# A change to a kernel

A Trainium2 kernel in raw Bass. Each change is traced through the code before it is run; then its result is given, and at the end why.

## The inputs

From the reference program:

~~~python
kernel_name = 'mk_perceiver_d2_seqx_r8_5f9300'
~~~

The reference program's inputs, by name, type and shape:

~~~text
x: float32 [2, 128, 256]
ctx_2048: float32 [2, 2048, 256]
L0_xattn_Wq: float32 [256, 256]
L0_xattn_Wk: float32 [256, 256]
L0_xattn_Wv: float32 [256, 256]
L0_attn_w_q: float32 [256, 2048]
L0_attn_b_q: float32 [2048]
L0_attn_w_k: float32 [256, 2048]
L0_attn_b_k: float32 [2048]
L0_attn_w_v: float32 [256, 2048]
L0_attn_b_v: float32 [2048]
L0_attn_w_o: float32 [2048, 256]
L0_attn_b_o: float32 [256]
L0_ffn_w1: float32 [682, 256]
L0_ffn_w3: float32 [682, 256]
L0_ffn_w2: float32 [256, 682]
L1_xattn_decay: float32 []
L1_xattn_W_in: float32 [256, 256]
L1_xattn_b_in: float32 [256]
L1_xattn_W_out: float32 [256, 256]
L1_xattn_b_out: float32 [256]
L1_xattn_gamma: float32 [256]
L1_xattn_beta: float32 [256]
L1_attn_W_mem: float32 [256, 288]
L1_attn_conv_k: float32 [4, 1, 288]
L1_attn_W_q: float32 [256, 512]
L1_attn_theta: float32 [1, 1, 32, 8, 8]
L1_attn_decay_slopes: float32 [28]
L1_attn_anchor_slopes: float32 [4]
L1_attn_score_scale: float32 [32]
L1_attn_W_re: float32 [32, 8, 48]
L1_attn_W_im: float32 [32, 8, 48]
L1_attn_norm_scale: float32 [1, 1, 32, 8]
L1_attn_W_out: float32 [768, 256]
L1_ffn_gate_w: float32 [16, 256]
L1_ffn_expert_gate_up: float32 [16, 352, 256]
L1_ffn_expert_down: float32 [16, 256, 176]
L1_ffn_shared_gate_up: float32 [1408, 256]
L1_ffn_shared_down: float32 [256, 704]
L1_ffn_shared_gate_vec: float32 [1, 256]
~~~

## The kernel

This version passes the check below. Parts that the changes do not touch are left out, as marked.

~~~python
from contextlib import ExitStack
import math
import concourse.bass as bass
from concourse import mybir
F32 = mybir.dt.float32
F16 = mybir.dt.float16
F32R = mybir.dt.float32r
U32 = mybir.dt.uint32
ALU = mybir.AluOpType
ACT = mybir.ActivationFunctionType
AX_X = mybir.AxisListType.X
P = 128
B, L, D = 2, 128, 256
KT = D // P
M = 2048
MB = M // P
NB = B * MB
# ... lines 18 to 23 left out
AH, AD = 16, 128
HID, HT_FFN = 682, 6
FCHUNK = HT_FFN * D // 4
CK, CH, CM = 32, 8, 8
NF = CK * CH * CM
FT = NF // P
# ... lines 30 to 40 left out
def build_program(nc, io):
    ctx = ExitStack()
    with ctx:
        sems = {}
        def sem(name):
            if name not in sems:
                sems[name] = ctx.enter_context(nc.semaphore(name))
            return sems[name]
# ... lines 49 to 70 left out
        mid = sb("mid", [P, AH * D + 3 * HT_FFN * D])
        w_o = mid[:, 0:AH * D].rearrange("p (h n) -> p h n", h=AH)
        w_ffn = mid[:, AH * D:].rearrange("p (w n) -> p w n", w=3)
        w_cm = mid[:, 0:KT * CONV * 288].rearrange("p (k w n) -> p k w n", k=KT, w=CONV)
        w_down = mid[:, 0:DT * D].rearrange("p (t n) -> p t n", t=DT)
        b_qkv = sb("b_qkv", [P, 3, AH])
        b_o = sb("b_o", [P, D])
        w_in = sb("w_in", [P, KT, D])
        w_out1 = sb("w_out1", [P, KT, D])
        b_in = sb("b_in", [P, KT])
# ... lines 81 to 85 left out
        w_ri = sb("w_ri", [P, 2, FT, 96])
        w_nrm = sb("w_nrm", [P, FT])
# ... lines 88 to 117 left out
        qT_x = w_ri[:].rearrange("p c t n -> p (c t n)")[:, 0:1024].bitcast(F16).rearrange(
# ... lines 119 to 122 left out
        w_abs = big[:, 12288:12288 + HT_FFN * D]
        fsc = sb("fsc", [P, 12])
        w_tern = [big[:, 12288 + w * 768:12288 + (w + 1) * 768].bitcast(F16) for w in range(2)] + [
            w_ffn[:, 0, 0:768].bitcast(F16)]
# ... lines 127 to 131 left out
        gsum = sb("gsum", [P, 1])
# ... lines 133 to 135 left out
        bg = sb("bg", [P, KT])
# ... lines 137 to 139 left out
        qkv_loads = [("w_attn", w_qkv[:, n, k], io[f"w_{c}"][:, k]) for n, c in enumerate("qkv") for k in range(KT)]
        loads = qkv_loads + [
            ("w_attn", w_o[:, 0:8], io["w_o"][:, 0:8]), ("w_attn", w_o[:, 8:16], io["w_o"][:, 8:16]),
            ("w_attn", b_qkv[:], io["b_qkv"]), ("w_attn", b_o[:], io["b_o"]),
            ("w_attn", mask[:], io["mask"]),
            ("w_ffn", w_ffn[:, 0], io["w_ffn"][:, 0]), ("w_ffn", w_ffn[:, 1], io["w_ffn"][:, 1]),
            ("w_ffn", w_ffn[:, 2], io["w_ffn"][:, 2]),
            ("w_sum", w_in[:], io["w_in"]), ("w_sum", w_out1[:], io["w_out1"]),
            ("w_sum", b_in[:], io["b_in"]), ("w_sum", vecs[:], io["vecs"]),
            ("w_phase", w_mem[:], io["w_mem"]), ("w_phase", w_conv[:], io["w_conv"]),
            ("w_phase", w_nrm[:], io["w_nrm"]), ("w_phase", small[:, 0:3], io["small"]),
# ... lines 151 to 153 left out
        loaded = {}
        for name, _, _ in loads:
            loaded[name] = loaded.get(name, 0) + 16
# ... lines 157 to 160 left out
        def _(sp):
# ... lines 162 to 170 left out
            for m in range(CTX_SLOTS, NB):
                sp.wait_ge(sem("ctx_weighted"), m - CTX_SLOTS + 1)
# ... lines 173 to 176 left out
            sp.wait_ge(sem("ctx_weighted"), NB)
            sp.wait_ge(sem("geo_summed"), 4)
            sp.dma_start(w_q4[:], io["w_q4"]).then_inc(sem("late_loaded"), 16)
            sp.wait_ge(sem("scores_done"), 2 * NB)
            sp.dma_start(w_ri[:], io["w_ri"]).then_inc(sem("w_ri_loaded"), 16)
# ... lines 182 to 184 left out
            sp.wait_ge(sem("qk_projected"), AH)
            sp.wait_ge(sem("v_projected"), AH // 2)
# ... lines 187 to 190 left out
            sp.wait_ge(sem("state_ready"), FT)
# ... lines 192 to 199 left out
        qk_half = halves[:, 1024:3072].rearrange("p (s c w k n) -> p s c w k n", s=2, c=2, w=2, k=KT)
        wv_half = halves[:, 3072:4096].rearrange("p (c k n) -> p c k n", c=2, k=KT)
# ... lines 202 to 207 left out
        oT_at = cut(4608, AH * 256).rearrange("p (h n) -> p h n", h=AH)
# ... lines 209 to 249 left out
        def layer_norm(dve, k, add=None, src=x, normed=True, apart=False):
            def normalise(b):
                dve.wait_ge(sem("ln_rstd"), B * k + b + 1)
                nc.vector.tensor_scalar(xn[:, b], src[:, b], mv[:, b, 0:1], rstd[:, b:b + 1], ALU.subtract,
                                        ALU.mult).then_inc(sem("ln_normed"), 1)
# ... lines 255 to 265 left out
        def ln_copy(dve, n, bank):
            dve.wait_ge(sem("ln_transposed"), n + 1)
            nc.vector.tensor_copy(xnT[:, :, :, 3:], ps[:, bank].rearrange("p (k b l) -> p k b l", k=KT, b=B)
                                  ).then_inc(sem("xnT_ready"), 1)
        def split_x(dve, half, bank, name):
# ... lines 271 to 274 left out
            nc.vector.tensor_tensor(half[:, 1], t, high, ALU.subtract).then_inc(sem(name + "_low"), 1)
# ... lines 276 to 298 left out
        def step(dve, ins):
            steps[0] += 1
            ins.then_inc(sem("dve_step"), 1)
            dve.wait_ge(sem("dve_step"), steps[0])
        def tensor_attention(pe):
            T = nc.tensor
            ln_transpose(pe, LN_OF["attn"], 7)
            pe.wait_ge(sem("w_attn"), loaded["w_attn"])
            def project_values(g):
                pe.wait_ge(sem("wv_low"), g + 1)
                if g:
                    pe.wait_ge(sem("v_copied"), g)
                for b in range(B):
                    for n, (c, d) in enumerate(HALF_PRODUCTS):
                        for kt in range(KT):
                            ins = T.matmul(ps[:, 2, b * 256:b * 256 + 256], xa_half[:, c, kt, b * P:b * P + P],
                                           wv_half[:, d, kt], start=(n + kt == 0), stop=(n == 2 and kt == KT - 1))
                ins.then_inc(sem("v_projected"), 1)
            for i in range(AH + 4):
                if i < AH:
                    if i >= 2:
                        pe.wait_ge(sem("qk_taken"), 2 * (i - 1))
                    pe.wait_ge(sem("qk_low"), i + 1)
                    for w in range(2):
                        for n, (c, d) in enumerate(HALF_PRODUCTS):
                            if i == w == 0 and n != 1:
                                pe.wait_ge(sem(("xa_high", None, "xa_low")[n]), 1)
                            for kt in range(KT):
                                ins = T.matmul(ps[:, i % 2, w * 256:w * 256 + 256], qk_half[:, i % 2, c, w, kt],
                                               xa_half[:, d, kt], start=(n + kt == 0), stop=(n == 2 and kt == KT - 1))
                    ins.then_inc(sem("qk_projected"), 1)
                if i < AH and i % 2 == 0:
                    project_values(i // 2)
                h = i - 1
                if 0 <= h < AH:
                    pe.wait_ge(sem("qk_taken"), 2 * (h + 1))
                    if h:
                        pe.wait_ge(sem("s_masked"), h)
                    for b in range(B):
                        ins = T.matmul(ps[:, 3, b * P:b * P + P], qT[:, h % 2, b * P:b * P + P],
                                       kT2[:, h % 2, b * P:b * P + P], start=True, stop=True)
                    ins.then_inc(sem("s_scored"), 1)
                h = i - 2
                if 0 <= h < AH:
                    pe.wait_ge(sem("p_normed"), h + 1)
                    if h:
                        pe.wait_ge(sem("pT_taken"), h)
                    for b in range(B):
                        ins = T.transpose(ps[:, 4, b * P:b * P + P], p_at[:, h % 2, b], id32[:])
                    ins.then_inc(sem("p_turned"), 1)
                h = i - 3
                if 0 <= h < AH:
                    pe.wait_ge(sem("pT_taken"), h + 1)
                    pe.wait_ge(sem("v_copied"), h // 2 + 1)
                    if h:
                        pe.wait_ge(sem("o_taken"), h)
                    for b in range(B):
                        ins = T.matmul(ps[:, 5, b * P:b * P + P], v_at[:, (h // 2) % 4, b, (h % 2) * AD:(h % 2 + 1) * AD],
                                       pT_at[:, h % 2, b], start=True, stop=True)
                    ins.then_inc(sem("o_summed"), 1)
                if i == 3:
                    pe.wait_ge(sem("u_ready"), 2)
                    for et in range(KT):
                        for kt in range(KT):
                            ins = T.matmul(ps[:, 6, et * B:et * B + B], w_in[:, kt, et * P:(et + 1) * P], usum[:, kt],
                                         start=(kt == 0), stop=(kt == KT - 1))
# ... lines 365 to 371 stand in the diff
                    for b in range(B):
                        for kt in range(KT):
                            ins = T.matmul(ps[:, 2, b * D:(b + 1) * D], smb[:, kt, b], w_out1[:, kt], start=(kt == 0),
                                           stop=(kt == KT - 1))
                    ins.then_inc(sem("summary_ready"), 1)
                h = i - 4
                if h == 0:
                    pe.wait_ge(sem("state_read"), 1)
                if 0 <= h < AH:
                    output_head(pe, h)
        def output_head(pe, h):
            pe.wait_ge(sem("o_taken"), h + 1)
            for b in range(B):
                ins = nc.tensor.matmul(ps[:, 6 + b, 0:D], oT_at[:, h, b * P:b * P + P], w_o[:, h],
                                       start=(h == 0), stop=(h == AH - 1))
                if h == AH - 1:
                    ins.then_inc(sem("attn_out"), 1)
        def head_weights(i):
            return w_qkv[:, 0:2, :, i * AD:(i + 1) * AD]
        def head_high(act, i):
            if i >= 2:
                act.wait_ge(sem("qk_projected"), i - 1)
            for w in range(2):
                nc.scalar.copy(qk_half[:, i % 2, 0, w], head_weights(i)[:, w]).then_inc(sem("qk_high"), 1)
        def value_weights(g):
            return w_qkv[:, 2, :, g * 256:(g + 1) * 256]
        def values_high(act, g):
            if g:
                act.wait_ge(sem("v_projected"), g)
            nc.scalar.copy(wv_half[:, 0], value_weights(g)).then_inc(sem("wv_high"), 1)
        def pool_attention(pool):
            def head_low(i):
                pool.wait_ge(sem("qk_high"), 2 * (i + 1))
                for w in range(2):
                    ins = nc.gpsimd.tensor_tensor(qk_half[:, i % 2, 1, w], head_weights(i)[:, w],
                                                  qk_half[:, i % 2, 0, w].bitcast(F32), ALU.subtract)
                ins.then_inc(sem("qk_low"), 1)
            def values_low(g):
# ... lines 410 to 418 stand in the diff
                    values_low(i // 2 + 1)
        def scalar_attention(act):
# ... lines 421 to 441 stand in the diff
                    act.wait_ge(sem("o_summed"), 2 * g - 6)
                nc.scalar.copy(v_at[:, g % 4].rearrange("p b n -> p (b n)"), ps[:, 2]).then_inc(sem("v_copied"), 1)
            for i in range(AH + 2):
                if i < AH and i % 2 == 0:
                    take_values(i // 2)
                h = i - 1
                if 0 <= h < AH:
                    act.wait_ge(sem("s_negmax"), h + 1)
                    if h >= 2:
                        act.wait_ge(sem("p_turned"), h - 1)
                    for b in range(B):
                        nc.scalar.activation(p_at[:, h % 2, b], s_at[:, h % 2, b], ACT.Exp,
                                             bias=st_at[:, h % 2, 0, b:b + 1],
                                             accum_out=st_at[:, h % 2, 1, b:b + 1]).then_inc(sem("p_exp"), 1)
                h = i - 2
                if 0 <= h < AH:
                    act.wait_ge(sem("p_turned"), h + 1)
                    if h >= 2:
                        act.wait_ge(sem("o_summed"), h - 1)
                    nc.scalar.copy(pT_at[:, h % 2], ps[:, 4, 0:256].rearrange("p (b n) -> p b n", b=B)
                                   ).then_inc(sem("pT_taken"), 1)
                if i + 2 < AH:
                    head_high(act, i + 2)
                    if i % 2 == 0:
                        values_high(act, i // 2 + 1)
        def vector_attention(dve, add_previous):
            V = nc.vector
            layer_norm(dve, LN_OF["attn"], add_previous, apart=True)
            dve.wait_ge(sem("ln_transposed"), 2)
            split_x(dve, xa_half, 7, "xa")
            dve.wait_ge(sem("w_sum"), loaded["w_sum"])
            dve.wait_ge(sem("w_attn"), loaded["w_attn"])
            def ternary(w, s):
                n = slice(s * FCHUNK, (s + 1) * FCHUNK)
                if w + s:
                    dve.wait_ge(sem("ffn_ternary"), 4 * w + s)
                step(dve, V.tensor_scalar(below, w_ffn[:, w, n], fsc[:, w + 9:w + 10], None, ALU.is_lt))
                V.scalar_tensor_tensor(w_tern[w][:, n], w_ffn[:, w, n], fsc[:, w + 6:w + 7], below, ALU.is_gt,
                                       ALU.subtract).then_inc(sem("ffn_ternary"), 1)
            for i in range(AH + 3):
                h = i - 2
                if 0 <= h < AH:
                    dve.wait_ge(sem("p_exp"), 2 * (h + 1))
                    step(dve, V.reciprocal(st_at[:, h % 2, 2], st_at[:, h % 2, 1]))
                    V.tensor_tensor(p_at[:, h % 2], p_at[:, h % 2],
                                    st_at[:, h % 2, 2, :, None].to_broadcast([P, B, L]), ALU.mult
                                    ).then_inc(sem("p_normed"), 1)
                if i < AH:
                    dve.wait_ge(sem("qk_projected"), i + 1)
                    if i >= 2:
                        dve.wait_ge(sem("s_scored"), i - 1)
                    V.tensor_scalar(qT[:, i % 2], ps[:, i % 2, 0:256], b_qkv[:, 0, i:i + 1], AD ** -0.5, ALU.add,
                                    ALU.mult).then_inc(sem("qk_taken"), 1)
                    V.tensor_scalar(kT2[:, i % 2], ps[:, i % 2, 256:512], b_qkv[:, 1, i:i + 1], None, ALU.add
                                    ).then_inc(sem("qk_taken"), 1)
                h = i - 1
                if 0 <= h < AH:
                    dve.wait_ge(sem("s_scored"), h + 1)
                    if h >= 2:
                        dve.wait_ge(sem("p_exp"), 2 * (h - 1))
                    V.tensor_tensor(s_at[:, h % 2], ps[:, 3, 0:256].rearrange("p (b n) -> p b n", b=B),
                                    mask[:, None, :].to_broadcast([P, B, L]), ALU.add).then_inc(sem("s_masked"), 1)
                    dve.wait_ge(sem("s_masked"), h + 1)
                    V.tensor_reduce(st_at[:, h % 2, 0], s_at[:, h % 2], AX_X, ALU.max, negate=True
                                    ).then_inc(sem("s_negmax"), 1)
                h = i - 3
                if 0 <= h < AH:
                    dve.wait_ge(sem("o_summed"), h + 1)
                    V.tensor_scalar(oT_at[:, h], ps[:, 5, 0:256], b_qkv[:, 2, h:h + 1], None, ALU.add
                                    ).then_inc(sem("o_taken"), 1)
                if i == 1:
                    dve.wait_ge(sem("ctx_weighted"), NB)
                    dve.wait_ge(sem("geo_summed"), 4)
                    V.tensor_reduce(gsum[:], gsums[:], AX_X, ALU.add).then_inc(sem("u_ready"), 1)
                    V.tensor_reduce(usum[:].rearrange("p k b -> p b k"), uacc[:], AX_X, ALU.add).then_inc(sem("u_ready"), 1)
                if i == 3:
                    dve.wait_ge(sem("state_summed"), 1)
# ... lines 519 to 541 stand in the diff
                                              vecs[:, 0:1, :].to_broadcast([P, B, D]), ALU.add))
            def add(b):
                dve.wait_ge(sem("attn_out"), b + 1)
                step(dve, V.tensor_tensor(x[:, b], x[:, b], ps[:, 6 + b, 0:D], ALU.add))
            return add
        def tensor_ffn(pe):
            T = nc.tensor
            ln_transpose(pe, LN_OF["ffn"], 0)
            pe.wait_ge(sem("ffn_ternary"), 12)
            for j in range(HT_FFN + 2):
                if j < HT_FFN:
                    if j >= 4:
                        pe.wait_ge(sem("g_ready"), j - 3)
                    for w in range(2):
                        for n, (c, kt) in enumerate((c, kt) for c in range(2) for kt in range(KT)):
                            if j == w == kt == 0:
                                pe.wait_ge(sem(("xf_high", "xf_low")[c]), 1)
                            i = T.matmul(ps[:, 1 + j % 4, w * 256:w * 256 + 256],
                                         w_tern[w][:, kt * HT_FFN * P + j * P:kt * HT_FFN * P + (j + 1) * P],
                                         xf_half[:, c, kt], start=(n == 0), stop=(n == 2 * KT - 1))
                    i.then_inc(sem("h_projected"), 1)
                t = j - 2
                if t >= 0:
                    pe.wait_ge(sem("g_split"), t + 1)
                    pe.wait_ge(sem("w2_ready"), 1)
                    for b in range(B):
                        for c in range(2):
                            i = T.matmul(ps[:, 5 + b, 0:D], g_half[:, t % 4, c, b * P:b * P + P],
                                         w2_tern[:, t * D:(t + 1) * D], start=(t + c == 0), stop=(t == HT_FFN - 1 and c == 1))
                    i.then_inc(sem("g_used"), 1)
        def scalar_ffn(act):
            ln_rstd(act, LN_OF["ffn"])
            nc.scalar.preload_act_table_set("silu_and_others")
            act.wait_ge(sem("qk_projected"), AH)
            act.wait_ge(sem("ffn_ternary"), 12)
            nc.scalar.copy(w2_tern, w_tern[2]).then_inc(sem("w2_ready"), 1)
            for j in range(HT_FFN + 1):
                if j < HT_FFN:
                    act.wait_ge(sem("h_projected"), j + 1)
                    if j >= 2:
                        act.wait_ge(sem("g_ready"), j - 1)
                    nc.scalar.activation(silu_f[:, j % 2], ps[:, 1 + j % 4, 0:256], ACT.Silu, scale=fsc[:, 3:4]
                                         ).then_inc(sem("h_gated"), 1)
                t = j - 1
                if t >= 0:
                    act.wait_ge(sem("g_ready"), t + 1)
# ... lines 588 to 590 left out
        def vector_ffn(dve, add_previous):
# ... lines 592 to 595 left out
            for j in range(HT_FFN + 1):
                if j < HT_FFN:
                    dve.wait_ge(sem("h_gated"), j + 1)
                    V.scalar_tensor_tensor(gT[:, j], ps[:, 1 + j % 4, 256:512], fsc[:, 4:5], silu_f[:, j % 2], ALU.mult,
                                           ALU.mult).then_inc(sem("g_ready"), 1)
                t = j - 1
                if t >= 0:
                    dve.wait_ge(sem("g_high"), t + 1)
                    V.tensor_tensor(g_half[:, t % 4, 1], gT[:, t], g_half[:, t % 4, 0].bitcast(F32), ALU.subtract
                                    ).then_inc(sem("g_split"), 1)
            dve.wait_ge(sem("g_used"), HT_FFN)
            def add(b):
                step(dve, V.scalar_tensor_tensor(x[:, b], ps[:, 5 + b, 0:D], fsc[:, 5:6], x[:, b], ALU.mult, ALU.add))
            return add
        def vector_summary(dve, add_previous):
# ... lines 611 to 616 left out
            def add(b):
                step(dve, V.scalar_tensor_tensor(xn[:, b], xn[:, b], mv[:, b, 0:1], vecs[:, 1], ALU.subtract, ALU.mult))
                dve.wait_ge(sem("ln_rstd"), B * LN_OF["summary2"] + b + 1)
                dve.wait_ge(sem("beta_added"), b + 1)
                step(dve, V.scalar_tensor_tensor(x[:, b], xn[:, b], rstd[:, b:b + 1], x[:, b], ALU.mult, ALU.add))
# ... lines 622 to 626 left out
        def tensor_phase(pe):
            T = nc.tensor
            ln_transpose(pe, LN_OF["phase"], 0)
            pe.wait_ge(sem("xnT_ready"), 2)
# ... lines 631 to 648 left out
            pe.wait_ge(sem("w_ri_ready"), 2)
# ... lines 650 to 655 left out
            for j in range(FT + 2):
                if j < FT:
# ... lines 658 to 675 left out
                if t >= 0:
# ... lines 677 to 684 left out
                    for b in range(B):
                        for c in range(2):
                            i = T.matmul(ps[:, 3 + 2 * (kq % 2) + b, jj * 96:jj * 96 + 96],
                                         pa[:, t % 3, c, 0, b * P:b * P + P], w_ri[:, 1 - c, t], start=(c == 0), stop=(c == 1))
                    i.then_inc(sem("y_summed"), 1)
                if j == FT - 1:
# ... lines 691 to 704 left out
            pe.wait_ge(sem("state_used"), FT)
# ... lines 706 to 708 left out
        def vector_phase(dve, add_previous):
# ... lines 710 to 712 left out
            def turn(kq, b):
                return V.scalar_tensor_tensor(turns[:, kq % 2, b].rearrange("p (k m) -> p k m", m=CM),
                                              kv_z[:, b, kq * 64:kq * 64 + 64, None].to_broadcast([P, 64, CM]),
                                              1.0 / TWO_PI,
                                              theta[:, kq * 512:kq * 512 + 512].rearrange("p (k m) -> p k m", m=CM),
                                              ALU.mult, ALU.mult)
            def nearest(kq, b=slice(0, B)):
                s = kq % 2
                return V.tensor_scalar(frac[s][:, b], turns[:, s, b], ROUND_MAGIC, ROUND_MAGIC, ALU.add, ALU.subtract)
            def fraction(kq, b=slice(0, B)):
                s = kq % 2
                return V.tensor_tensor(frac[s][:, b], turns[:, s, b], frac[s][:, b], ALU.subtract)
            def scale_y(kq, b):
# ... lines 726 to 728 left out
                V.tensor_tensor(ysc[:, kq % 2, b], ps[:, 3 + 2 * (kq % 2) + b, 0:384].rearrange("p (k n) -> p k n", n=SW),
                                iden[:, b, kq * 8:kq * 8 + 8, None].to_broadcast([P, 8, SW]), ALU.mult
# ... lines 731 to 743 left out
            step(dve, V.tensor_tensor(pw[:], kv_z[:, :, 256:288], small[:, 1:2, :].to_broadcast([P, B, 32]), ALU.mult))
            step(dve, V.tensor_scalar(pw[:], pw[:], 20.0, -20.0, ALU.min, ALU.max))
            V.tensor_tensor(pw[:], pw[:], logw[:, 5:6, :].to_broadcast([P, B, 32]), ALU.add).then_inc(sem("logp_ready"), 1)
# ... lines 747 to 750 left out
            for b in range(B):
                for u in range(2):
                    i = V.tensor_scalar(tri_w[:, 0, 0, b, u], tri[:], pw[:, b, u:u + 1], None, ALU.mult)
# ... lines 754 to 759 left out
            for j in range(FT):
# ... lines 761 to 766 left out
                V.tensor_tensor(pa[:, j % 3].rearrange("p c h n -> p c (h n)"),
                                ps[:, 1 + j % 2][:, None, :].to_broadcast([P, 2, 512]), query_pairs(kq), ALU.mult
# ... lines 769 to 788 left out
            for b in range(B):
                V.tensor_tensor(yv[:, b, 576:768].rearrange("p (k n) -> p k n", n=24), ysc[:, 1, b, :, 0:24], ysg[1][:, b],
                                ALU.mult).then_inc(sem("last_y_gated"), 1)
# ... lines 792 to 796 left out
        def scalar_phase(act):
# ... lines 798 to 800 left out
            def waves(kq):
# ... lines 802 to 809 left out
                nc.scalar.activation(turns[:, s], frac[s], ACT.Abs).then_inc(sem("abs_ready"), 1)
# ... lines 811 to 850 left out
        def pool_phase(pool):
            G = nc.gpsimd
            def gate_y(kq):
                pool.wait_ge(sem("y_silu"), kq + 1)
                for b in range(B):
                    G.tensor_tensor(yv[:, b, kq * 192:kq * 192 + 192].rearrange("p (k n) -> p k n", n=24),
                                    ysc[:, kq % 2, b, :, 0:24], ysg[kq % 2][:, b], ALU.mult).then_inc(sem("y_gated"), 1)
            for j in range(FT):
                kq, jj = j // 4, j % 4
                pool.wait_ge(sem("state_used"), j + 1)
                G.tensor_tensor(pa[:, j % 3, :, 0], pa[:, j % 3, :, 0], pa[:, j % 3, :, 1], ALU.add
                                ).then_inc(sem("out_summed"), 1)
                if jj == 2 and kq < 2:
                    pool.wait_ge(sem("nearest_ready"), kq + 1)
                    G.tensor_tensor(frac[kq % 2], turns[:, kq % 2], frac[kq % 2], ALU.subtract
# ... lines 866 to 879 left out
        def tensor_experts(pe):
            T = nc.tensor
            ln_transpose(pe, LN_OF["moe"], 0)
            pe.wait_ge(sem("xnT_ready"), 3)
            pe.wait_ge(sem("w_moe"), loaded["w_moe"])
# ... lines 885 to 946 left out
        def pool_experts(pool):
            for u in range(UNITS):
                pool.wait_ge(sem("gu_high"), u + 1)
                nc.gpsimd.tensor_tensor(gu_half[:, u % 2, 1], unit_weights(u),
                                        gu_half[:, u % 2, 0].bitcast(F32), ALU.subtract).then_inc(sem("gu_low"), 1)
# ... lines 952 to 989 left out
        def vector_experts(dve, add_previous):
# ... lines 991 to 996 left out
            dve.wait_ge(sem("logits_taken"), 1)
            step(dve, V.tensor_reduce(lmax, lg[:, :, 0:16], AX_X, ALU.max))
            V.tensor_tensor(ex[:, :, 0:16], lg[:, :, 0:16], lmax[:, :, None].to_broadcast([P, B, 16]), ALU.subtract
                            ).then_inc(sem("lg_shifted"), 1)
            dve.wait_ge(sem("shared_exp"), 1)
            step(dve, V.tensor_scalar(ex[:, :, 16:17], ex[:, :, 16:17], 1.0, None, ALU.add))
            step(dve, V.reciprocal(ex[:, :, 16:17], ex[:, :, 16:17]))
            step(dve, V.tensor_copy(cw[:, :, E:UNITS], ex[:, :, 16:17].to_broadcast([P, B, SHARED])))
            def rank(b):
                step(dve, V.max(top[:, b], ex[:, b, 0:16]))
                step(dve, V.max_index(topi[:, b], top[:, b], ex[:, b, 0:16]))
            for k in range(B * UNITS):
                u, b = ORDER[k // B], k % B
                dve.wait_ge(sem("g_gated"), k + 1)
                V.scalar_tensor_tensor(H[:, b, u * EI:(u + 1) * EI], ps[:, 2 + k % 4, EI:2 * EI], cw[:, b, u:u + 1],
                                       esg[:, k % 4], ALU.mult, ALU.mult).then_inc(sem("h_ready"), 1)
                if k == 0:
                    dve.wait_ge(sem("routes_exp"), 1)
                    rank(0)
                if k == 1:
                    rank(1)
                if k == 2:
                    step(dve, V.tensor_copy(topf, topi))
                    step(dve, V.tensor_tensor(eq, iota[:, None, None, :].to_broadcast([P, B, TOPK, E]),
                                              topf[:, :, 0:TOPK, None].to_broadcast([P, B, TOPK, E]), ALU.is_equal))
                if k == 3:
                    step(dve, V.tensor_reduce(msk, eq.rearrange("p b k n -> p b n k"), AX_X, ALU.add))
                    step(dve, V.tensor_tensor(msk, msk, ex[:, :, 0:16], ALU.mult))
                if k == 4:
                    step(dve, V.tensor_reduce(cws, msk, AX_X, ALU.add))
                    step(dve, V.reciprocal(cws, cws))
                if k == 5:
                    step(dve, V.tensor_tensor(cw[:, :, 0:E], msk, cws[:, :, None].to_broadcast([P, B, E]), ALU.mult))
            for b in range(B):
                dve.wait_ge(sem("downed"), B * (DT // 2 - 1) + b + 1)
                V.tensor_tensor(x[:, b], x[:, b], ps[:, b, 0:D], ALU.add).then_inc(sem("x_final"), 1)
        def tensor_rest(pe):
            for part in (tensor_attention, tensor_ffn, tensor_phase, tensor_experts):
                part(pe)
        def scalar_rest(act):
            for part in (scalar_attention, scalar_ffn, scalar_summary, scalar_phase, scalar_experts):
                part(act)
        def vector_rest(dve, add_context):
            add = add_context
            for part in (vector_attention, vector_ffn, vector_summary, vector_phase, vector_experts):
                add = part(dve, add)
        def pool_rest(pool):
# ... lines 1044 to 1053 stand in the diff
                for w in range(CONV):
                    G.tensor_tensor(w_cm[:, kt, w], w_mem[:, kt], w_conv[:, w], ALU.mult).then_inc(sem("w_cm_ready"), 1)
# ... lines 1056 to 1061 stand in the diff
        def _(dve):
            V = nc.vector
            V.memset(ones[:], 1.0).then_inc(sem("ones_set"), 1)
            V.memset(zer, 0.0).then_inc(sem("zeros_set"), 1)
            V.memset(xnT[:, :, :, 0:3], 0.0)
            V.memset(v_sb, 0.0).then_inc(sem("v_cleared"), 1)
            dve.wait_ge(sem("v_cleared"), 1)
            V.memset(v_sb[:, :, :, 8:9], 1.0)
            V.memset(v_sb[:, :, :, 33:34], 1.0)
            dve.wait_ge(sem("x_loaded"), 32)
            layer_norm(dve, LN_OF["xattn"])
            ln_copy(dve, 0, 0)
            def decay_rate():
                dve.wait_ge(sem("decay_exp"), 1)
                step(dve, V.tensor_scalar(dec[:, 1:2], dec[:, 0:1], 1.0, None, ALU.add))
                step(dve, V.reciprocal(dec[:, 2:3], dec[:, 1:2]))
            def decay_weights(t):
                first = geo[:, t * P - 1:t * P] if t else 0.0
                V.tensor_tensor_scan(geo[:, t * P:(t + 1) * P], dec[:, 2:3].to_broadcast([P, P]),
                                     ones[:, 0:1].to_broadcast([P, P]), first, ALU.mult, ALU.add
                                     ).then_inc(sem("geo_ready"), 1)
                dve.wait_ge(sem("geo_ready"), t + 1)
            def mean_squares_q(b):
                dve.wait_ge(sem("q_squared"), b + 1)
                V.tensor_reduce(qms[:, b], qsq[:, b].rearrange("p (h d) -> p h d", d=XD), AX_X, ALU.add
                                ).then_inc(sem("q_meansq"), 1)
            def norm_q(b):
                dve.wait_ge(sem("q_rstd"), b + 1)
                step(dve, V.tensor_tensor(xn[:, b].rearrange("p (h d) -> p h d", d=XD),
                                          qraw[:, b].rearrange("p (h d) -> p h d", d=XD),
                                          qrs[:, b, :, None].to_broadcast([P, XH, XD]), ALU.mult))
            def pack_q(b):
                qn = xn[:, b]
                pack = qpack[:, b].rearrange("p (h s r d) -> p h s r d", s=2, r=2, d=XD)
                qn3 = qn.rearrange("p (h d) -> p h d", d=XD)
                step(dve, V.tensor_copy(pack[:, :, 0, 0], qn3))
                step(dve, V.tensor_tensor(pack[:, :, 1, 0], qn3, pack[:, :, 0, 0], ALU.subtract))
                V.tensor_copy(pack[:, :, :, 1], pack[:, :, :, 0]).then_inc(sem("q_packed"), 1)
            def take_q(b):
                dve.wait_ge(sem("q_transposed"), b + 1)
                V.tensor_copy(qT_x[:, b], ps[:, 7].bitcast(F16).rearrange("p (g n) -> p g n", g=GROUPS)
                              ).then_inc(sem("q_ready"), 1)
            def take_k(t):
                dve.wait_ge(sem("kv_projected"), t + 1)
                V.tensor_copy(kraw[:, t % 2], ps[:, 7, 0:256]).then_inc(sem("k_taken"), 1)
            def take_v(t):
# ... lines 1108 to 1117 left out
            def pack_keys(t):
                dve.wait_ge(sem("k_rstd"), t + 1)
                knb = kn.rearrange("p (h d) -> p h d", d=XD)
                V.tensor_tensor(knb, kraw[:, t % 2].rearrange("p (h d) -> p h d", d=XD),
                                krs[:, t % 2, :, None].to_broadcast([P, XH, XD]), ALU.mult
# ... lines 1123 to 1129 left out
                V.tensor_tensor(pack[:, :, 0, 1], knb, pack[:, :, 0, 0], ALU.subtract).then_inc(sem("k_low"), 1)
                dve.wait_ge(sem("k_low"), t + 1)
                halves_of = kpack[:, t % 2].rearrange("p (h s c) -> p h s c", s=2, c=16)
                V.tensor_copy(halves_of[:, :, 1], halves_of[:, :, 0]).then_inc(sem("k_packed"), 1)
            def take_keys(t):
                dve.wait_ge(sem("k_transposed"), t + 1)
                if t >= 2:
                    dve.wait_ge(sem("scores_done"), 2 * (t - 1))
                V.tensor_copy(kT[:, t % 2], ps[:, 7 if t else 5].bitcast(F16).rearrange("p (g m) -> p g m", g=GROUPS)
                              ).then_inc(sem("k_ready"), 1)
            def take_acc(b):
                dve.wait_ge(sem("pv_done"), SUBS * MB * (b + 1))
                for c in range(2):
                    V.tensor_copy(accs[:, b, c * 256:(c + 1) * 256], ps[:, 6, c * 256:(c + 1) * 256]
                                  ).then_inc(sem("acc_taken"), 1)
            dve.wait_ge(sem("wkv_high"), 1)
            V.tensor_tensor(wkv_half[:, 1], w_xkv, wkv_half[:, 0].bitcast(F32), ALU.subtract).then_inc(sem("wkv_split"), 1)
            decay_rate()
            mean_squares_q(0)
            decay_weights(0)
            take_k(0)
            norm_q(0)
            mean_squares(0)
            pack_q(0)
            pack_keys(0)
            take_k(1)
            take_keys(0)
            take_v(1)
            mean_squares(1)
            decay_weights(1)
            pack_keys(1)
            for t in range(NB):
                if t + 2 < NB:
                    take_k(t + 2)
                    take_v(t + 2)
                    if t + 2 < MB:
                        decay_weights(t + 2)
                    mean_squares(t + 2)
                if t == 6:
                    take_q(1)
                if t + 1 < NB:
                    take_keys(t + 1)
                if t == MB:
                    take_acc(0)
                if t + 2 < NB:
                    pack_keys(t + 2)
                if t == 1:
                    mean_squares_q(1)
                if MB <= t < MB + 4:
# ... lines 1179 to 1184 stand in the diff
                dve.wait_ge(sem("acc_transposed"), b + 1)
                t = ps[:, ACC_BANKS[b]].rearrange("p (j g r c) -> p j g r c", j=4, g=4, r=2)
                step(dve, V.reciprocal(rden[:, b].rearrange("p (h o) -> p h o", o=1),
                                       ps[:, ACC_BANKS[b]].rearrange("p (h c) -> p h c", c=16)[:, :, 8:9]))
                rd = rden[:, b].rearrange("p (j g r) -> p j g r", j=4, g=4)
                heads = xn[:, b].rearrange("p (r g j d) -> p r j g d", r=2, g=4, j=4)
                for r in range(2):
                    i = V.tensor_tensor(heads[:, r], t[:, :, :, r, 0:8],
                                        rd[:, :, :, r, None].to_broadcast([P, 4, 4, XD]), ALU.mult)
                i.then_inc(sem("heads_taken"), 1)
                dve.wait_ge(sem("heads_taken"), b + 1)
                step(dve, V.tensor_tensor(x[:, b], x[:, b], xn[:, b], ALU.add))
            vector_rest(dve, add_context)
        @block.gpsimd
        def _(pool):
            G = nc.gpsimd
            def square_keys(t):
                pool.wait_ge(sem("k_taken"), t + 1)
                G.tensor_tensor(ksq[:, t % 2], kraw[:, t % 2], kraw[:, t % 2], ALU.mult).then_inc(sem("k_squared"), 1)
            def split_context(t):
                pool.wait_ge(sem(f"ctx_loaded{t % CTX_SLOTS}"), 16 * (t // CTX_SLOTS + 1))
                if t >= 2:
                    pool.wait_ge(sem("kv_projected"), t - 1)
                G.tensor_copy(ctx_half[:, t % 2, 0], ctxT[:, t % CTX_SLOTS]).then_inc(sem("ctx_high"), 1)
                pool.wait_ge(sem("ctx_high"), t + 1)
                G.tensor_tensor(ctx_half[:, t % 2, 1], ctxT[:, t % CTX_SLOTS], ctx_half[:, t % 2, 0].bitcast(F32),
                                ALU.subtract).then_inc(sem("ctx_split"), 1)
            def weigh_context(t):
                pool.wait_ge(sem("geo_ready"), min(t + 1, MB))
                g = geo[:, None, (t % MB) * P:(t % MB + 1) * P].to_broadcast([P, KT, P])
                if t % MB == 0:
                    G.tensor_tensor(uacc[:, t // MB], ctxT[:, t % CTX_SLOTS], g, ALU.mult).then_inc(sem("ctx_weighted"), 1)
                    return
                pool.wait_ge(sem("ctx_weighted"), t)
                G.tensor_tensor(gprod[:], ctxT[:, t % CTX_SLOTS], g, ALU.mult).then_inc(sem("ctx_weighed"), 1)
                pool.wait_ge(sem("ctx_weighed"), t - t // MB)
                G.tensor_tensor(uacc[:, t // MB], uacc[:, t // MB], gprod[:], ALU.add).then_inc(sem("ctx_weighted"), 1)
            def pack_q1():
                b = 1
                pool.wait_ge(sem("q_rstd"), 2)
                qn = xn[:, b]
                G.tensor_tensor(qn.rearrange("p (h d) -> p h d", d=XD), qraw[:, b].rearrange("p (h d) -> p h d", d=XD),
                                qrs[:, b, :, None].to_broadcast([P, XH, XD]), ALU.mult).then_inc(sem("q1_normed"), 1)
                pool.wait_ge(sem("q1_normed"), 1)
                pack = qpack[:, b].rearrange("p (h s r d) -> p h s r d", s=2, r=2, d=XD)
                qn1 = qn.rearrange("p (h d) -> p h d", d=XD)
                for r in range(2):
                    G.tensor_copy(pack[:, :, 0, r], qn1).then_inc(sem("q1_high"), 1)
                pool.wait_ge(sem("q1_high"), 2)
                for r in range(2):
                    i = G.tensor_tensor(pack[:, :, 1, r], qn1, pack[:, :, 0, r], ALU.subtract)
# ... lines 1236 to 1243 left out
            for t in range(2, NB):
                square_keys(t)
                if t + 2 < NB:
# ... lines 1247 to 1252 left out
        def _(act):
# ... lines 1254 to 1299 left out
            for t in range(NB):
                for c in range(SUBS):
                    exps(SUBS * t + c)
                    if c == 1 and t + 2 < NB:
# ... lines 1304 to 1308 left out
        def _(pe):
            T = nc.tensor
            def project(t):
# ... lines 1312 to 1322 left out
                i.then_inc(sem("kv_projected"), 1)
            def turn_keys(t):
                pe.wait_ge(sem("k_packed"), t + 1)
                if t >= 1:
                    pe.wait_ge(sem("kv_taken"), min(t + 2, NB))
# ... lines 1328 to 1373 left out
            pe.wait_ge(sem("xnT_ready"), 1)
# ... lines 1375 to 1393 left out
            for t in range(NB):
# ... lines 1395 to 1408 left out
                if t + 1 < NB:
# ... lines 1410 to 1419 left out
                if t != MB and t + 3 < NB:
                    project(t + 3)
            values(SUBS * NB - 3)
            values(SUBS * NB - 2)
            values(SUBS * NB - 1)
            turn_acc(1)
            tensor_rest(pe)
def layout(inputs):
# ... lines 1428 to 1438 left out
    A["ctx"] = c.transpose(0, 1, 4, 3, 2).reshape(NB, P, KT, P)
# ... lines 1440 to 1445 left out
    A["b_qkv"] = np.stack([f[f"L0_attn_b_{n}"].reshape(AH, AD).T for n in "qkv"], 1)
    A["b_o"] = rows(f["L0_attn_b_o"])
    w1, w3 = (tiles(padded(f[f"L0_ffn_{n}"], HT_FFN * P).T).reshape(P, -1) for n in ("w1", "w3"))
    w2 = tiles(padded(f["L0_ffn_w2"].T, HT_FFN * P)).reshape(P, -1)
    A["w_ffn"] = np.stack([w1, w3, w2], 1)
# ... lines 1451 to 1453 left out
    A["b_in"] = f["L1_xattn_b_in"].reshape(KT, P).T
# ... lines 1455 to 1460 left out
    w = np.zeros((2, FT, 2, CH, CM, 2, SW), np.float32)
    for c, n in enumerate(("W_re", "W_im")):
        a = f[f"L1_attn_{n}"].reshape(FT, 2, CH, 1, SW)
        for k in range(2):
            w[c, :, k, :, :, k] = a[:, k]
    A["w_ri"] = w.reshape(2, FT, P, 96).transpose(2, 0, 1, 3)
    A["w_nrm"] = np.broadcast_to(f["L1_attn_norm_scale"].reshape(FT, 2 * CH, 1), (FT, 2 * CH, CM)).reshape(FT, P).T
# ... lines 1468 to 1495 left out
~~~

## The check

Each version is built for the chip and then run in the instruction-level simulator with its race detector on. The run must end, and the outputs must be finite and agree with the reference within bounds. A version can fail by a data race, a semaphore race, a deadlock, NaN or inf, wrong values, a read of memory that it has not written, or a refusal by the build. The simulator fills memory that was never written with NaN and refuses most reads of bytes that still belong to an earlier tile.

## Change 1, to the kernel above

~~~diff
--- before.py
+++ after.py
@@ -365,7 +365,7 @@
                     pe.wait_ge(sem("ffn_abs"), 3)
                     ins = T.matmul(ps[:, 6, 8:11], ones[:], fsc[:, 0:3], start=True, stop=True)
                     ins.then_inc(sem("state_summed"), 1)
-                if i == AH - 1:
+                if i == AH:
                     pe.wait_ge(sem("state_taken"), 1)
                     pe.wait_ge(sem("v_copied"), AH // 2)
                     pe.wait_ge(sem("w_sum"), loaded["w_sum"])
@@ -410,9 +410,6 @@
                 pool.wait_ge(sem("wv_high"), g + 1)
                 nc.gpsimd.tensor_tensor(wv_half[:, 1], value_weights(g), wv_half[:, 0].bitcast(F32), ALU.subtract
                                         ).then_inc(sem("wv_low"), 1)
-            head_low(0)
-            values_low(0)
-            head_low(1)
             for i in range(AH - 2):
                 head_low(i + 2)
                 if i % 2 == 0:
@@ -421,21 +418,21 @@
             act.wait_ge(sem("w_attn"), loaded["w_attn"])
             act.wait_ge(sem("kv_projected"), NB)
             ln_rstd(act, LN_OF["attn"], 0)
-            head_high(act, 0)
-            values_high(act, 0)
-            head_high(act, 1)
+            act.wait_ge(sem("w_ffn"), loaded["w_ffn"])
+            def sum_magnitudes(n):
+                if n:
+                    act.wait_ge(sem("ffn_abs"), n)
+                nc.scalar.activation(w_abs, w_ffn[:, n], ACT.Abs, accum_out=fsc[:, n:n + 1]).then_inc(sem("ffn_abs"), 1)
+            for n in range(2):
+                sum_magnitudes(n)
             ln_rstd(act, LN_OF["attn"], 1)
+            sum_magnitudes(2)
             act.wait_ge(sem("w_phase"), loaded["w_phase"])
             nc.scalar.activation(logw[:, 0], small[:, 0], ACT.Abs).then_inc(sem("slope_step"), 1)
             act.wait_ge(sem("slope_step"), 1)
             nc.scalar.activation(logw[:, 1], logw[:, 0], ACT.Exp, scale=-1.0).then_inc(sem("slope_step"), 1)
             act.wait_ge(sem("slope_step"), 2)
             nc.scalar.activation(logw[:, 2], logw[:, 1], ACT.Ln, bias=1.0).then_inc(sem("slope_log"), 1)
-            act.wait_ge(sem("w_ffn"), loaded["w_ffn"])
-            for n in range(3):
-                if n:
-                    act.wait_ge(sem("ffn_abs"), n)
-                nc.scalar.activation(w_abs, w_ffn[:, n], ACT.Abs, accum_out=fsc[:, n:n + 1]).then_inc(sem("ffn_abs"), 1)
             def take_values(g):
                 act.wait_ge(sem("v_projected"), g + 1)
                 if g >= 4:
@@ -519,23 +516,25 @@
                     V.tensor_copy(state[:, 0:11], ps[:, 6, 0:11]).then_inc(sem("state_read"), 1)
                     dve.wait_ge(sem("state_read"), 1)
                     V.tensor_scalar(fsc[:, 3:6], state[:, 8:11], 1.0 / (HID * D), None, ALU.mult).then_inc(sem("ffn_scaled"), 1)
-                    step(dve, V.tensor_scalar(bg[:], b_in[:], gsum[:, 0:1], None, ALU.mult))
                     dve.wait_ge(sem("ffn_scaled"), 1)
                     step(dve, V.tensor_scalar(fsc[:, 6:9], fsc[:, 3:6], 0.5, None, ALU.mult))
                     step(dve, V.tensor_scalar(fsc[:, 9:12], fsc[:, 3:6], -0.5, None, ALU.mult))
+                if i == 4:
+                    for b in range(B):
+                        step(dve, V.tensor_tensor(x[:, b], x[:, b], b_o[:], ALU.add))
+                if i == 5:
+                    step(dve, V.tensor_scalar(bg[:], b_in[:], gsum[:, 0:1], None, ALU.mult))
                     for et in range(KT):
                         step(dve, V.tensor_scalar(smean[:, et], state[:, et * B:et * B + B], bg[:, et:et + 1], 1.0 / M,
                                                   ALU.add, ALU.mult))
                     V.tensor_copy(smb, smean[:, :, :, None].to_broadcast([P, KT, B, P])).then_inc(sem("state_taken"), 1)
                 if 6 <= i < 18:
                     ternary(*divmod(i - 6, 4))
-                if i == AH // 2:
+                if i == 2:
                     dve.wait_ge(sem("slope_log"), 1)
                     step(dve, V.tensor_scalar(logw[:, 3], small[:, 0], 0.0, None, ALU.max))
                     step(dve, V.tensor_tensor(logw[:, 4], logw[:, 3], logw[:, 2], ALU.add))
                     step(dve, V.tensor_tensor(logw[:, 5], logw[:, 4], small[:, 2], ALU.mult))
-                    for b in range(B):
-                        step(dve, V.tensor_tensor(x[:, b], x[:, b], b_o[:], ALU.add))
                 if i == AH + 1:
                     dve.wait_ge(sem("summary_ready"), 1)
                     step(dve, V.tensor_tensor(sumo, ps[:, 2].rearrange("p (b n) -> p b n", b=B),
@@ -1044,10 +1043,6 @@
             G = nc.gpsimd
             pool_attention(pool)
             pool.wait_ge(sem("w_phase"), loaded["w_phase"])
-            pool.wait_ge(sem("w_ri_loaded"), 16)
-            for c in range(2):
-                G.tensor_tensor(w_ri[:, c], w_ri[:, c], w_nrm[:, :, None].to_broadcast([P, FT, 96]), ALU.mult
-                                ).then_inc(sem("w_ri_ready"), 1)
             pool.wait_ge(sem("attn_out"), B)
             pool.wait_ge(sem("xf_low"), 1)
             for kt in range(KT):
@@ -1056,6 +1051,11 @@
             for b in range(B):
                 pool.wait_ge(sem("ln_normed"), B * LN_OF["summary"] + b + 1)
                 G.tensor_tensor(x[:, b], x[:, b], vecs[:, 2], ALU.add).then_inc(sem("beta_added"), 1)
+            pool.wait_ge(sem("w_ri_loaded"), 16)
+            pool.wait_ge(sem("xnT_ready"), 2)
+            for c in range(2):
+                G.tensor_tensor(w_ri[:, c], w_ri[:, c], w_nrm[:, :, None].to_broadcast([P, FT, 96]), ALU.mult
+                                ).then_inc(sem("w_ri_ready"), 1)
             pool_phase(pool)
             pool_experts(pool)
         @block.vector
@@ -1179,6 +1179,20 @@
                     n = t - MB
                     V.tensor_reduce(gsums[:, n:n + 1], geo[:, n * 512:(n + 1) * 512], AX_X, ALU.add
                                     ).then_inc(sem("geo_summed"), 1)
+            def first_head_weights(i):
+                V.tensor_copy(qk_half[:, i, 0], head_weights(i)).then_inc(sem("qk_high"), 2)
+                dve.wait_ge(sem("qk_high"), 2 * (i + 1))
+                V.tensor_tensor(qk_half[:, i, 1], head_weights(i), qk_half[:, i, 0].bitcast(F32), ALU.subtract
+                                ).then_inc(sem("qk_low"), 1)
+            dve.wait_ge(sem("w_attn"), loaded["w_attn"])
+            dve.wait_ge(sem("kv_projected"), NB)
+            dve.wait_ge(sem("ctx_weighted"), NB)
+            first_head_weights(0)
+            V.tensor_copy(wv_half[:, 0], value_weights(0)).then_inc(sem("wv_high"), 1)
+            dve.wait_ge(sem("wv_high"), 1)
+            V.tensor_tensor(wv_half[:, 1], value_weights(0), wv_half[:, 0].bitcast(F32), ALU.subtract
+                            ).then_inc(sem("wv_low"), 1)
+            first_head_weights(1)
             def add_context(b):
                 if b == 1:
                     take_acc(1)
~~~

### Trace

1. The hunks, in order.
 - `tensor_attention`: the `summary_ready` block moves from `i == AH - 1` (15) to `i == AH` (16); PSUM bank 2, `smb`, waits `state_taken`, `v_copied` 8, `w_sum`.
 - `pool_attention`: `head_low(0)`, `values_low(0)`, `head_low(1)` removed.
 - `scalar_attention`: `head_high(0)`, `values_high(0)`, `head_high(1)` removed; the three `w_abs` sums move ahead of `ln_rstd(..., 1)` and the `logw` chain.
 - `vector_attention`: `b_o` add goes to i=4, `bg`/`smean`/`smb` to i=5, the `logw` chain to i=2.
 - `pool_rest`: the `w_ri` scaling moves after `w_cm` and the beta adds, with a new wait `xnT_ready` 2.
 - Vector block: head weights 0 and 1 and value weights 0 are split on Vector before `add_context`.

2. Semaphore `qk_high`. Scalar's `head_high(i)` adds 1 twice per head; Vector's copy adds 2 per head, so heads 0 and 1 give 4. Scalar's next is `head_high(act, i + 2)` at i=0, for head 2, giving 6. Pool's `head_low(2)` waits `2 * 3 = 6`. Could Scalar's increments for head 2 meet Vector's wait `qk_high >= 4`? `head_high(2)` waits `qk_projected >= 1`, and PE's first head waits `qk_low >= 1`, which only `first_head_weights(0)` supplies. At that moment `qk_high` is 2, and head 1 may still be pending on Vector: `first_head_weights(1)` copies (+2) and waits 4. Meanwhile Scalar could add 2 for head 2 once `qk_projected` and `v_projected` have reached 1. Does anything hold Scalar or PE until Vector's copy for head 1 has finished?

3. PE's path to `qk_projected` 1: `ln_transpose(pe, LN_OF["attn"], 7)` needs the attention layer norm, whose `normalise` runs on Vector in `layer_norm(dve, LN_OF["attn"], add_previous, apart=True)`, after `first_head_weights(1)` in program order. That helper waits `qk_high >= 4` on Vector before its subtraction is issued. PE also waits `xa_high` for the first product, and `split_x(dve, xa_half, 7, "xa")` follows on Vector. So head 2's increments come after Vector passed its wait, and the wait at 4 can be met only by Vector's own two increments. Likewise `qk_low`: Vector gives 1 and 2, Pool's `head_low(2)` waits `qk_high` 6 and gives 3.
 Pool's wait for 6: 4 from Vector are long done, 2 from Scalar. One semaphore with two producers, the first wholly ahead of the second through the layer norm chain. The wait on `wv_high >= 1` is met by Vector's copy; Scalar's `values_high(act, 1)` waits `v_projected >= 1`, which itself needs `wv_low >= 1`. `values_low(1)` waits `wv_high >= 2`. Counts agree.

4. Does Pool's loop start at the right place without the prologue? It runs `head_low(i + 2)` and, for even i, `values_low(i // 2 + 1)`: heads 2..15, groups 1..7. Scalar's loop makes the same set. Writes of the low half of slot 0 for head 2 happen after `qk_high` 6, behind `qk_projected >= 1`, so PE has read slot 0. The low write by Vector for head 0 is ordered before PE's read, hence before Pool's write.

5. Operands of the new Vector code. `qk_half[:, i, 0]` is `[P, w, k, n]` = 2×2×128, and `head_weights(i)` is `w_qkv[:, 0:2, :, i*128:(i+1)*128]`, also 2×2×128; partition plus three free dims. `bitcast(F32)` on the high half mirrors `qk_half[:, i % 2, 0, w].bitcast(F32)`. Wrote high rounded (the destination dtype stands in an unprinted line; Scalar's copy used the same view). `tensor_copy` and `tensor_tensor` on SBUF are legal on Vector. Both inputs begin at partition 0. `wv_half[:, 0]` is 2×256 against `value_weights(0)`, 2×256.

6. What else lives in `halves`, and which waits protected it? The old Scalar copies came after `w_attn`, `kv_projected >= NB` and `ln_rstd(attn, 0)`; the old Pool writes came after everything Pool did in cross attention. The new code waits `w_attn`, `kv_projected >= NB` and `ctx_weighted >= NB`. `qk_half` is `halves[:, 1024:3072]`, `wv_half` 3072:4096; the earlier tenants are cross-attention buffers such as `ctx_half` or `wkv_half`, whose definitions are left out. `kv_projected` NB ends PE reads of `ctx_half` and `wkv_half`; `ctx_weighted` NB ends Pool's context work, with `ctx_split` preceding the projection. This choice of waits matches those tenants: `ctx_half` readers on Pool, and PE.
 `w_qkv` may alias the context area; its loads have semaphore `w_attn`, waited for. Other tenants (`ksq`, `kpack`, `kraw`) cannot be placed from the printed lines. A PE or Scalar reader such as probabilities would not be behind it in order. Old Scalar code ran in `scalar_rest`, after all its exps, and after `ln_rstd(attn, 0)`, thus after `add_context(0)`. Batch 1's `take_acc(1)` comes after `add_context(0)` in the layer norm. The drop is therefore Scalar's program order behind its last `exps` and `acc_transposed` for b=0.

7. Deadlock check on the Vector block. `w_attn` depends on SP loads issued after unseen waits. Could any require Vector's `add_context`? Earlier, Scalar needed `w_attn` before `ln_rstd(attn, 0)`, and Vector's `normalise(0)` waits for that; PE waits it before projecting. Work needed by `take_acc(1)` is `pv_done`, from PE and Scalar exps, both ahead of `scalar_rest`. `acc_taken` 0 was at t == MB. If the `w_attn` loads wait for `scores_done` 2·NB or `pv_done`, none needs Vector past the loop: keys and values are all packed within it. `kv_projected` NB and `ctx_weighted` NB need only loop work (`geo_ready` MB is signalled for t up to 15).

8. Scalar's reordered sums. `sum_magnitudes(0)` writes `w_abs` = `big[:, 12288:...]`. Before, it ran after `ln_rstd(attn, 1)`, which is after `add_context(1)`; now it runs after `ln_rstd(attn, 0)`. What tenant of `big` at 12288 could still be in use for batch 1's tail? `layer_norm` with `apart=True` lets batch 0 proceed alone; the remaining work is `take_acc(1)` (`accs`), `turn_acc(1)`, and `heads_taken`. `accs`' location is not printed. The probabilities are consumed by PE's `values(...)` up to `values(SUBS * NB - 1)`; Scalar's first sum waits `w_ffn`, a load into `mid`, and `kv_projected`. `w_ffn` has its own load order after `w_attn`. Whether `big` past 12288 holds probabilities read by the last `values` cannot be settled: `big` is not printed.

9. The old order of the `fsc` consumers: PE at i=3 waits `ffn_abs` 3. Scalar provides it before its loop. Is `sum_magnitudes(2)` after `ln_rstd(1)` safe? `ln_rstd(1)` needs Vector's batch 1, which waits nothing from the sums. `ln_rstd(attn, 0)` needs `add_context(0)`. No cycle.

10. Vector loop, i=2: waits `slope_log` 1, which Scalar signals before its loop, unconditionally after `ffn_abs` work. It needs `w_phase`: `act.wait_ge(sem("w_phase"), ...)` was already ahead of Scalar's loop. `logw[:, 3]` and `[:, 5]` read `small`, whose load Scalar waited for. No other writer of `logw` appears between.
 i=4: `x + b_o`, `w_attn` waited, and `add(0)` comes later. i=5: `bg` uses `gsum` from i=1 (`u_ready`), `state` copied at i=3 with `state_read` waited. `smb` is then signalled; its storage is undisclosed, but it was written at i=3 before, later now. `ternary(0,0)` at i=6 follows with `fsc[:, 6:12]` written at i=3.

11. PE's summary at i=16: bank 2's last value projection was g=7 at i=14, copied by `v_copied` 8. Scalar's `take_values(7)` is at its i=14. Vector waits `summary_ready` at i = AH + 1 = 17. At PE i=16 the preceding steps there are head h=15's scores, h=14's transpose, h=13's `o_summed`; the PE step precedes `output_head(12)`. Vector before its i=17: at i=16 it needs `p_exp` for 14 from Scalar, and `s_scored` 16 and `o_summed` 14, the last two issued by PE earlier or at 16 in front of the block. At i=17 it first needs `p_exp` for 15 (Scalar h=15, i=16, needing `p_turned` 14), then `o_summed` 15 at PE i=17. PE i=17 waits `p_normed` 16, signalled at the top of Vector i=17, and `pT_taken` 15. So `o_summed` 15 comes before the `summary_ready` wait, and PE's summary was issued at i=16. No cycle.

12. Pool's `w_ri` scaling. `w_ri` also holds `qT_x`, and it is DMA-written under `w_ri_loaded`. The new wait `xnT_ready` 2 is signalled by the phase's transposition copy on Vector; `ln_copy` for xattn gave 1. PE waits `xnT_ready` 2 then `w_ri_ready` 2. Does Vector produce `xnT_ready` 2 without needing `w_ri_ready`? The phase layer norm needs `add(b)` with `beta_added`, which Pool gives before the wait, and `w_cm` is also before it. PE's `ln_transpose` precedes its own `w_ri_ready` wait. The scaling must precede PE's use, which `w_ri_ready` 2 guards, and `pool_phase` starts with `state_used` 1, which PE and Vector can feed only after `w_ri_ready`; Pool signals it first. Lines 631–648 lie between but cannot depend on Pool's `w_ri`.

13. Weighing. Counters, trip counts and slots close; no cycle was found. The riskiest new accesses are Vector's early writes into `halves` and Scalar's earlier `w_abs`; the first is fenced by `dve.wait_ge(sem("kv_projected"), NB)` and `dve.wait_ge(sem("ctx_weighted"), NB)`, the second by the `kv_projected` wait and `ln_rstd(act, LN_OF["attn"], 0)`, with aliasing left undetermined. The remaining exposure is a data race on an unprinted alias. The forecast is a pass.

Verdict before the run: it passes the check (chance of passing: 73 in 100).

### Result

The version passed the check. It also gave the right result on a Trainium2 chip.

## Why change 1 passed

A near version failed with a data race:

~~~text
RaceCondition: Single-core race (core 0)
WRITE(sb_arena) without proper synchronization with prior op READ(sb_arena) which is Pool instruction #166, but this WRITE is only synchronized with Pool instructions through #165.
Prior Instruction I-1951 :  PL TensorTensor wait:S[ctx_weighted]>=31 out=[dt.float32@sb_gprod_set:[[256, 128], [1, 256]]] in=[dt.float32@sb_arena_set+768:[[9792, 128], [1, 256]], dt.float32@sb_w_q4_set+1920:[[2048, 128], [0, 2], [1, 128]]] op=AluOpType.mult  update:S[ctx_weighed]++1
[cut]
~~~

From that version to this one:

~~~diff
--- before.py
+++ after.py
@@ -1187,4 +1187,5 @@
             dve.wait_ge(sem("w_attn"), loaded["w_attn"])
             dve.wait_ge(sem("kv_projected"), NB)
+            dve.wait_ge(sem("ctx_weighted"), NB)
             first_head_weights(0)
             V.tensor_copy(wv_half[:, 0], value_weights(0)).then_inc(sem("wv_high"), 1)
~~~

The riskiest access is Vector's write of `kT2[:, 1]` into `sb_arena`, at i=1 of `vector_attention`. Pool's `head_low(0)` stood behind all its context work, and PE's first projection waited for it through `qk_low`; Vector's split carries no such order, so the later write needs a fence of its own.

The near version lacked only `dve.wait_ge(sem("ctx_weighted"), NB)`. Its message names a Pool TensorTensor that waits `ctx_weighted` >= 31, writes `sb_gprod_set` and increments `ctx_weighed`. That is the `gprod` product of `weigh_context` at t = 31, reading tile 31's `ctxT` slot inside `sb_arena`. The writing instruction is cut; it is Vector's write of `kT2[:, 1]` at i=1, ahead of the `ctx_weighted` wait of that step.

`kv_projected` at NB shows only that PE has consumed the split context, and `w_attn` evidently did not order this Pool read either. The last add in `weigh_context` raises `ctx_weighted` to 32 = NB, after waiting for that product, so the added wait orders the read before the write. The deciding rule comes from the message, that a write must be synchronised with an earlier read of the same bytes, and from the code's counts.

The definitions of `halves` and `kT2` are not printed, nor is the full chain that protected Scalar's former copies.

The shared counter `qk_high` also holds: Scalar's increments for head 2 wait for `qk_projected`, which follows a layer norm issued after Vector's wait at 4.

The trace in hindsight. The forecast was right. Step 6 came nearest: it named `ctx_weighted` NB as the end of Pool's context work, which holds the read in the near version's message, but it set that wait against tenants of `halves` and not against Vector's later write into `sb_arena`. Step 1 is false in one point, which did not matter to the result: only the first two `w_abs` sums move ahead of `ln_rstd(act, LN_OF["attn"], 1)`, while `sum_magnitudes(2)` stands after it and ahead of the `logw` chain, as step 9 has it. Steps 6 and 8 rested on left-out definitions of `halves`, `big` and `accs`, and step 7 on unseen SP load order. The simulator pass shows no race and no deadlock in this build over those aliases and loads; the right result on the chip is one further run, not a proof of order. Steps 2 and 3 closed the two-producer counter on printed lines.

To carry over. When the work behind a semaphore moves to another engine, list the later writes that were ordered through its old chain and every engine still reading the bytes they reuse, and see that each write is still ordered after each reader's last access, for example by a wait, here `ctx_weighted` at NB.
